# A change to a kernel

A Trainium2 kernel in raw Bass. Each change is traced through the code before it is run; then its result is given, and at the end why.

## The inputs

From the reference program:

~~~python
kernel_name = 'mk_xattn_ffn_d2_seqx_r8_34bc14'
~~~

The reference program's inputs, by name, type and shape:

~~~text
x: float32 [1, 1024, 128]
ctx_1024: float32 [1, 6404, 128]
mask_BxS2_ik0: int32 [1, 6404]
L0_xattn_Wq: float32 [128, 128]
L0_xattn_bq: float32 [128]
L0_xattn_Wk: float32 [128, 128]
L0_xattn_bk: float32 [128]
L0_xattn_Wv: float32 [128, 128]
L0_xattn_bv: float32 [128]
L0_ffn_norm_scale: float32 [128]
L0_ffn_wg: float32 [128, 16]
L0_ffn_bg: float32 [16]
L0_ffn_w1: float32 [16, 128, 256]
L0_ffn_b1: float32 [16, 256]
L0_ffn_w2: float32 [16, 128, 128]
L0_ffn_b2: float32 [16, 128]
L1_xattn_ln_l_w: float32 [128]
L1_xattn_ln_l_b: float32 [128]
L1_xattn_ln_c_w: float32 [128]
L1_xattn_ln_c_b: float32 [128]
L1_xattn_Wq: float32 [128, 1024]
L1_xattn_Wkv: float32 [128, 2048]
L1_xattn_Wo: float32 [1024, 128]
L1_xattn_bo: float32 [128]
L1_ffn_Wg: float32 [128, 8]
L1_ffn_We: float32 [8, 128, 128]
~~~

## The kernel

This version passes the check below. Parts that the changes do not touch are left out, as marked.

~~~python
import math
from contextlib import ExitStack
import concourse.bass as bass
from concourse import mybir
F32 = mybir.dt.float32
F16 = mybir.dt.float16
BF16 = mybir.dt.bfloat16
I32 = mybir.dt.int32
ALU = mybir.AluOpType
ACT = mybir.ActivationFunctionType
AX = mybir.AxisListType
P = 128
SQ = 1024
QT = SQ // P
SK = 6404
KT = -(-SK // P)
KC = -(-SK // 512)
KT4 = 4 * KC
KPAD = KT4 * P
LAST = SK - (KT - 1) * P
D = 128
H = 16
W0 = 8
QUADS = H // 4
D1 = 64
VW = 2 * D1 + 1
# ... lines 27 to 33 left out
EPS = 1e-5
LIMIT = 7.0
ALPHA = 1.702
MASKED = -10000.0
NO_KEY = -30000.0
CLIP = 11.0
SA = 16.0
SW = 256.0
SCORE = SA * SA
MASK_ROW = 24
MAX_ROW = 25
EXP_HI = math.exp(CLIP + SHIFT1)
EXP_LO = math.exp(-CLIP + SHIFT1)
WINDOW = 4
SPREAD = -MASKED - 200.0
ENTRY_SPREAD = 0.98 * SPREAD / 2 * SCORE / W0
C_ID = 0
C_ROWSEL = C_ID + P
C_NLOW_K = C_ROWSEL + 4
C_NLOW_Q = C_NLOW_K + 1
C_ADD_K = C_NLOW_Q + 1
C_ADD_Q = C_ADD_K + 1
C_MASKROW = C_ADD_Q + 1
C_TRI = C_MASKROW
C_LN = C_TRI + E0 * E0
C_VROW = C_LN + 4
C_N = C_VROW + 1
EW = 3 * P + 2
EWBUF = 4
ARENA = 39984
W1_AT = 18240
PROJ = 3 * KC + 2
AHEAD = 3
def build(nc, x, ctx, ctx_t, mask, consts, mask_sel, w0, b0, bv0, norm_scale, wg0, bg0, ew0, b2,
          ln1, w1, wo, bo, wg1, we1, out):
    with ExitStack() as stack:
        def sb(name, shape, dt):
            return stack.enter_context(nc.sbuf_tensor(name, shape, dt))
        def psum(name, shape, dt):
            return stack.enter_context(nc.psum_tensor(name, shape, dt))
        def sem(name):
            return stack.enter_context(nc.semaphore(name))
        cst = sb("cst", [P, C_N], F32)
        cn_hi = sb("cn_hi", [P, KPAD], F16)
        cn_lo = sb("cn_lo", [P, KPAD], F16)
        probs = sb("probs", [P, 2, SQ], F32)
        xres = sb("xres", [P, QT, D], F32)
        xhat = sb("xhat", [P, QT, D], F32)
        small = sb("small", [P, 1792], F32)
        arena = sb("arena", [P, ARENA], F32)
        class Region:
            def __init__(self, of, at=0):
                self.of, self.at = of, at
            def take(self, n, dt=F32):
                words = n if dt in (F32, I32) else -(-n // 2)
                v = self.of[:, self.at:self.at + words]
                self.at += words
                return v if dt == F32 else v.bitcast(dt)
        r = Region(arena)
        cT_hi = r.take(KPAD, F16)
        cT_lo = r.take(KPAD, F16)
        v0_at = r.at
        v0 = r.take(KT4 * H * (VW0 + 1), F16).rearrange("p (t h w) -> p t h w", h=H, w=VW0 + 1)
        w0_hi = r.take(2 * 512 + D, F16)
        w0_lo = r.take(2 * 512 + D, F16)
        xT_hi = r.take(SQ, F16)
        xT_lo = r.take(SQ, F16)
        msel = r.take(KC * P, F16)[0:KC, :]
        mask_rows = r.take(512, F16)[0:KC, :]
        qz_at = r.at
        qz = r.take(H * SQ, F16).rearrange("p (h n) -> p h n", h=H)
        ks_at = r.at
        ks = r.take(QUADS * KPAD, F16).rearrange("p (g n) -> p g n", g=QUADS)
        assert r.at <= ARENA
        r = Region(arena, ks_at)
        c_raw = r.take(KT4 * D).rearrange("p (t d) -> p t d", d=D)
        cT = r.take(KPAD)
        r = Region(arena, qz_at)
        xb = r.take(2 * 512).rearrange("p (b n) -> p b n", b=2)
        yf = r.take(2 * 512).rearrange("p (b n) -> p b n", b=2)
        cbn = r.take(KT4 * 6).rearrange("p (t s) -> p t s", s=6)
        r = Region(arena, v0_at)
        mask_i = r.take(512, I32)[0:KC, :]
        msel_f = r.take(KC * P)[0:KC, :]
        r = Region(arena)
        probs0 = [probs[:, 0, :], probs[:, 1, :], r.take(SQ), r.take(SQ)]
        plow0 = [r.take(SQ, F16), r.take(SQ, F16)]
        w0f = probs[:, :, :].rearrange("p b n -> p (b n)")[:, 0:2 * 512 + D]
        kf = probs[:, :, :].rearrange("p b (c n) -> p (b c) n", n=512)
        qtmp = xhat[:, 0:4, :].rearrange("p t d -> p (t d)").bitcast(F16)
        mp = probs[:, :, :].rearrange("p b n -> p (b n)")[:, 0:KC * H * QT].rearrange(
            "p (c h q) -> p c h q", h=H, q=QT)
        maxsel = xhat[:, :, :].rearrange("p (b t) d -> p b t d", b=2)
        h0 = xhat
        r = Region(arena)
        fT = r.take(SQ)
        ewb = r.take(EWBUF * EW).rearrange("p (b n) -> p b n", b=EWBUF)
        fab = r.take(7 * SQ)
        fa, fb, fsig = ([fab[:, (2 * i + j) * SQ:(2 * i + j + 1) * SQ] for j in range(2)] for i in range(3))
        fs = fab[:, 6 * SQ:7 * SQ]
        xn = r.take(QT * D).rearrange("p (t d) -> p t d", d=D)
        gT = r.take(SQ)[0:E0, :]
        b2s = r.take(D)[0:E0, :]
        nscale = r.take(D)
        wg0s = r.take(E0)
        bg0s = r.take(E0)
        bos = r.take(D)
        assert r.at <= W1_AT
        r = Region(arena, W1_AT)
        w1_hi = r.take(2 * H * P + H * D1, F16)
        w1_lo = r.take(2 * H * P + H * D1, F16)
        w1f_at = r.at
        w1f = r.take(2 * H * P + H * D1)
        r = Region(arena, w1f_at)
        wos = r.take(8 * D).rearrange("p (c n) -> p c n", c=8)
        we1s = r.take(E1 * D)
        xT1 = r.take(SQ)
        bo1 = r.take(D)
        wg1s = r.take(E1)
        r = Region(arena, w1f_at + 2 * H * P + H * D1)
        lat_hi = r.take(SQ, F16)
        lat_lo = r.take(SQ, F16)
        q1_hi = r.take(2 * SQ, F16).rearrange("p (b n) -> p b n", b=2)
        q1_lo = r.take(2 * SQ, F16).rearrange("p (b n) -> p b n", b=2)
        v1b = r.take(KT4 * (VW + 1), F16).rearrange("p (t w) -> p t w", w=VW + 1)
        probs1 = [probs[:, 0, :], probs[:, 1, :], r.take(SQ), r.take(SQ)]
        proj_f = r.take(4 * 256).rearrange("p (b n) -> p b n", b=4)
        acc_f = r.take(QT * VW).rearrange("p (q w) -> p q w", w=VW)
        acc_s = r.take(QT * D1).rearrange("p (q w) -> p q w", w=D1)
        assert r.at <= ARENA, r.at
        plow1 = [xhat[:, 4 * b:4 * b + 4, :].rearrange("p t d -> p (t d)").bitcast(F16) for b in range(2)]
        r = Region(arena)
        k1 = r.take(2 * KPAD, F16).rearrange("p (b n) -> p b n", b=2)
        v1a = r.take(KT4 * (VW + 1), F16).rearrange("p (t w) -> p t w", w=VW + 1)
        o1 = r.take(QT * H * D1).rearrange("p (t n) -> p t n", t=QT)
        assert r.at <= W1_AT, r.at
        v1 = [v1a, v1b]
        oT = arena[:, 0:8 * SQ].rearrange("p (c n) -> p c n", c=8)
        wk1_hi, wk1_lo = (w[:, 0:H * P].rearrange("p (h n) -> p h n", h=H) for w in (w1_hi, w1_lo))
        wq1_hi, wq1_lo = (w[:, H * P:2 * H * P].rearrange("p (h n) -> p h n", h=H) for w in (w1_hi, w1_lo))
# ... lines 174 to 187 left out
        mx = r.take(H * QT)
# ... lines 189 to 210 left out
        def rowsel(j):
            return cst[:, C_ROWSEL + j:C_ROWSEL + j + 1]
        S = psum("S", [P, 2, SQ], F32)
        A = psum("A", [P, 4, 512], F32)
        S4 = S[:, :, :].rearrange("p b (c n) -> p (b c) n", n=512)
        T4 = A[:, :, :]
        M4 = [S4[:, 0:2, :], S4[:, 2:4, :], T4[:, 0:2, :], T4[:, 2:4, :]]
        ld_cst = sem("ld_cst")
        ld_x = sem("ld_x")
# ... lines 220 to 245 left out
        k0_f = sem("k0_f")
        k0_hi = sem("k0_hi")
        k0_done = sem("k0_done")
        v0_psum = sem("v0_psum")
        v0_done = sem("v0_done")
        v0_hi = sem("v0_hi")
        v0_ones = sem("v0_ones")
        q0_psum = sem("q0_psum")
        q0_f = sem("q0_f")
        q0_done = sem("q0_done")
        bounds_ready = sem("bounds_ready")
        boundsT_ready = sem("boundsT_ready")
        window_ready = sem("window_ready")
        mx_psum = sem("mx_psum")
        mx_read = sem("mx_read")
        maxsel_ready = sem("maxsel_ready")
        maxT_ready = sem("maxT_ready")
        maxT_read = sem("maxT_read")
        scores_ready = [sem("scores_ready0"), sem("scores_ready1")]
        exp_done = [sem("exp_done0"), sem("exp_done1")]
        clipped = sem("clipped")
        low_ready = [sem("low_ready0"), sem("low_ready1")]
        pv_done = [sem("pv_done0"), sem("pv_done1")]
        acc_zero = sem("acc_zero")
        acc_read = sem("acc_read")
        acc_copied = sem("acc_copied")
        acc_rec = sem("acc_rec")
        acc_summed = sem("acc_summed")
        head_done = sem("head_done")
        v1_last = sem("v1_last")
        w1_split = sem("w1_split")
# ... lines 277 to 307 left out
        PIECE = KPAD // 4
        block = stack.enter_context(nc.Block())
        @block.sync
        def _(sp):
# ... lines 312 to 318 left out
            for dst, src in ((b2s, b2), (nscale, norm_scale), (wg0s, wg0), (bg0s, bg0)):
                sp.dma_start(dst, src).then_inc(ld_ffn0, 16)
            for b in range(EWBUF):
                sp.dma_start(ewb[:, b, :], ew0[b, :, :]).then_inc(ld_ew[b], 16)
# ... lines 323 to 329 left out
            for dst, src in ((wos, wo), (we1s, we1), (bo1, bo), (wg1s, wg1)):
                sp.dma_start(dst, src).then_inc(ld_end, 16)
            sp.wait_ge(out_ready, 1)
            sp.dma_start(out.rearrange("(t p) d -> p t d", p=P), xres[:, :, :]).then_inc(stored, 16)
# ... lines 334 to 337 left out
            def step(ins):
                steps[0] += 1
                ins.then_inc(pool_step, 1)
                pool.wait_ge(pool_step, steps[0])
            nc.gpsimd.memset(c_raw[:, KT - 1:KT4, :], 0.0).then_inc(raw_zeroed, 1)
            pool.sem_inc(cn_done, 2)
            def cn_low(c, b):
                n = bass.ds(512 * c, 512)
                pool.wait_ge(yf_ready, c + 3)
                pool.wait_ge(cn_done, c + 2)
                nc.gpsimd.tensor_tensor(cn_lo[:, n], yf[:, b, :], cn_hi[:, n], ALU.subtract).then_inc(cn_done, 1)
# ... lines 349 to 359 left out
            def low(n, o, f, h):
                pool.wait_ge(proj_done, n + 3)
                pool.wait_ge(proj_read, n + 2)
                nc.gpsimd.tensor_tensor(o, f, h, ALU.subtract).then_inc(proj_done, 1)
# ... lines 364 to 420 left out
        def act_sqrt(act, n, std, var):
            act.wait_ge(var_ready, n)
            nc.scalar.activation(std, var, ACT.Sqrt).then_inc(std_ready, 1)
        @block.scalar
        def _(act):
            for dst, src, s in ((w0f, w0, ld_w0), (b0s, b0, ld_b0), (bvs, bv0, ld_b0),
                                (mask_i, mask, ld_mask), (msel_f, mask_sel, ld_mask), (cT, ctx_t, ld_ctx_t)):
                act.dma_start(dst, src).then_inc(s, 16)
            act_sqrt(act, 1, xstd, xvar)
            act.wait_ge(hatT_ready, 1)
            nc.scalar.activation(xT_hi, S[:, 0, :], ACT.Copy, scale=SA).then_inc(hatT_copied, 1)
            act.wait_ge(ld_ctx_t, 16)
            for i in range(4):
                nc.scalar.activation(cT_hi[:, i * PIECE:(i + 1) * PIECE], cT[:, i * PIECE:(i + 1) * PIECE],
                                     ACT.Copy, scale=SA).then_inc(cT_hi_ready, 1)
            act_sqrt(act, 2, cstd, cvar)
            act.sem_inc(yf_ready, 2)
            def scaled(c, b):
                act.wait_ge(tr_done, c + 3)
                act.wait_ge(cn_done, c + 1)
                nc.scalar.activation(cn_hi[:, bass.ds(512 * c, 512)], S4[:, b, :], ACT.Identity, bias=ln1c[:, 3:4],
                                     scale=ln1c[:, 2:3])
                nc.scalar.activation(yf[:, b, :], S4[:, b, :], ACT.Identity, bias=ln1c[:, 3:4],
                                     scale=ln1c[:, 2:3]).then_inc(yf_ready, 1)
            with act.Fori(0, KC // 2) as i:
                for b in range(2):
                    scaled(2 * i + b, b)
            scaled(KC - 1, 0)
            for g in range(QUADS):
                act.wait_ge(q0_psum, g + 1)
                if g >= 2:
                    act.wait_ge(q0_done, g - 1)
                nc.scalar.activation(probs[:, g % 2, :], S[:, g % 2, :], ACT.Identity, bias=qkcol[:, g:g + 1],
                                     scale=SA / (SA * SW * math.sqrt(W0))).then_inc(q0_f, 1)
            act.sem_inc(k0_f, 4)
            act.sem_inc(exp_done[0], 2)
            def attention0(C0, NC):
                with act.Fori(0, NC) as c:
                    for g in range(QUADS):
                        act.wait_ge(k0_psum, 4 * c + g + 1)
                        act.wait_ge(k0_done, 4 * c + g + 1)
                        nc.scalar.activation(kf[:, g, :], S4[:, g, :], ACT.Identity, bias=qkcol[:, QUADS + g:QUADS + g + 1],
                                             scale=1.0 / SW).then_inc(k0_f, 1)
                    for u in range(4):
                        act.wait_ge(v0_psum, 4 * c + u + 1)
                        nc.scalar.activation(v0[:, 4 * (C0 + c) + u, :, W0:2 * W0],
                                             T4[:, u, 0:D].rearrange("p (h w) -> p h w", w=W0),
                                             ACT.Copy, scale=1.0 / SW).then_inc(v0_hi, 1)
                nc.scalar.preload_act_table(ACT.Exp)
                act.wait_ge(mx_read, 4 * NC * H + 4)
                act.wait_ge(maxT_read, 8)
                with act.Fori(0, NC * H) as n:
                    for u in range(4):
                        g = 4 * n + u
                        act.wait_ge(scores_ready[0], g + 1)
                        act.wait_ge(pv_done[0], g + 1)
                        nc.scalar.activation(probs0[u], S[:, u % 2, :], ACT.Exp, scale=1.0 / SCORE)\
                            .then_inc(exp_done[0], 1)
            act.wait_ge(q0_done, QUADS)
            act.wait_ge(window_ready, 1)
            with act.If(act.value_load(window[0:1, :], min_val=0, max_val=1) > 0):
                attention0(KC - WINDOW, WINDOW)
            with act.Else():
                attention0(0, KC)
            act_sqrt(act, 3, xstd, xvar)
# ... lines 486 to 493 left out
            with act.Fori(0, E0 // EWBUF) as i:
                for b in range(EWBUF):
# ... lines 496 to 503 left out
                    act.wait_ge(a_ready, e + 1)
                    nc.scalar.activation(fsig[b % 2], fa[b % 2], ACT.Sigmoid, scale=ALPHA).then_inc(sig_ready, 1)
            act_sqrt(act, 5, xstd, xvar)
            act_sqrt(act, 6, xstd, xvar)
            act.wait_ge(hatT_ready, 3)
            nc.scalar.activation(probs[:, 0, :], S[:, 0, :], ACT.Identity, bias=ln1c[:, 1:2],
                                 scale=ln1c[:, 0:1]).then_inc(latf_ready, 1)
            nc.scalar.preload_act_table(ACT.Exp)
            def evacuate(n, out_hi, scale, width, at, bank, rows=P):
                act.wait_ge(proj_psum, n + 1)
                src = T4[0:rows, bank, 0:width]
                f = proj_f[0:rows, :, :].rearrange("p b n -> p (b n)")[:, at:at + width]
                nc.scalar.activation(out_hi, src if len(out_hi.shape) == 2 else src.rearrange(
                    "p (t w) -> p t w", w=D1), ACT.Copy, scale=scale).then_inc(proj_hi, 1)
                nc.scalar.activation(f, src, ACT.Copy, scale=scale).then_inc(proj_read, 1)
            def k1_slot(n, c, half, b, bank):
                act.wait_ge(proj_done, n + 3 - half)
                evacuate(n, k1[:, b, bass.ds(512 * c + 256 * half, 256)], 1.0 / SW, 256, 256 * half,
                         bank)
            def v1_slot(n, c, b, last, bank):
# ... lines 524 to 531 left out
                nc.scalar.activation(o[0:LAST, 4 * c + 2, D1:2 * D1], T4[0:LAST, bank, 2 * D1:3 * D1], ACT.Copy,
                                     scale=1.0 / SW).then_inc(proj_hi, 1)
                nc.scalar.activation(proj_f[:, 2, 0:3 * D1], T4[:, bank, 0:3 * D1], ACT.Copy,
                                     scale=1.0 / SW).then_inc(proj_read, 1)
            def q1_slot(n, half, b, bank):
                act.wait_ge(proj_done, n + 3)
                evacuate(n, q1_hi[:, b, half * 512:half * 512 + 512], 1.0 / SW, 512, 0, bank)
            def slots1(h, b, c, u, first=None, last=False, early=False):
                n = h * PROJ + 3 * c + (2 if first is None else first)
                bank = 3 - u if early else 3
                if u < 2:
                    k1_slot(n + u, c, u, b, bank)
                elif u == 2:
                    v1_slot(n + 2, c, b, last, bank)
                elif first is not None:
                    q1_slot(n + 3, first, b, bank)
            def exp1(g, u):
                act.wait_ge(scores_ready[1], g + 1)
                act.wait_ge(pv_done[1], g + 1)
                nc.scalar.activation(probs1[u % 4], S[:, u % 2, :], ACT.Exp, bias=shift1,
                                     scale=1.0 / (SCORE * math.sqrt(D1))).then_inc(exp_done[1], 1)
            def copy_sums(h):
                act.wait_ge(pv_done[1], (h + 1) * KT4 + 4)
                act.wait_ge(head_done, h + 1)
                for k in range(3):
                    q = slice(3 * k, min(3 * k + 3, QT))
                    w = (q.stop - q.start) * VW
                    last = nc.scalar.copy(acc_f[:, q, :], T4[:, k, 0:w].rearrange("p (q w) -> p q w", w=VW))
                last.then_inc(acc_copied, 1)
            def head1(h, hb, first_head=False, last_head=False):
                def chunk(c, first=None, last=False):
                    for u in range(4):
                        if first == 0 and u == 0 and not first_head:
                            copy_sums(h - 1)
                        if not last_head:
                            slots1(h + 1, 1 - hb, c, u, first, last)
                        if not (last and last_head and u >= 4 - AHEAD):
                            exp1(h * KT4 + 4 * c + u + AHEAD, u + AHEAD)
# ... lines 570 to 603 left out
        def _(pe):
            def transposes(n, src, dst):
                pe.wait_ge(hat_ready, n)
                for t in range(QT):
                    last = nc.tensor.transpose(dst[:, t * P:(t + 1) * P], src[:, t, :], ident)
                last.then_inc(hatT_ready, 1)
            def split_product(o, l_hi, l_lo, r_hi, r_lo, **kw):
                nc.tensor.matmul(o, l_hi, r_hi, start=True, stop=False, **kw)
                nc.tensor.matmul(o, l_lo, r_hi, start=False, stop=False, **kw)
                return nc.tensor.matmul(o, l_hi, r_lo, start=False, stop=True, **kw)
# ... lines 614 to 617 left out
            def ctx_transposes(c, b):
                pe.wait_ge(xb_ready, c + 1)
                pe.wait_ge(yf_ready, c + 1)
                for u in range(4):
                    last = nc.tensor.transpose(S4[:, b, u * P:(u + 1) * P], xb[:, b, u * P:(u + 1) * P], ident)
                last.then_inc(tr_done, 1)
# ... lines 624 to 639 left out
            def hi(p, q):
                return p[:, q * P:(q + 1) * P].bitcast(BF16)[:, 1::2]
# ... lines 642 to 645 left out
            def attention0(C0, NC):
                pe.wait_ge(cT_hi_ready, 5)
                with pe.Fori(0, NC) as c:
                    for g in range(QUADS):
                        pe.wait_ge(k0_f, 4 * c + g + 1)
                        chunk = bass.ds(512 * (C0 + c), 512)
                        w = slice(512 + g * P, 512 + (g + 1) * P)
                        nc.tensor.matmul(S4[:, g, :], w0_hi[:, w], cT_hi[:, chunk], start=True, stop=False)
                        nc.tensor.matmul(S4[:, g, :], w0_lo[:, w], cT_hi[:, chunk], start=False, stop=False)
                        nc.tensor.matmul(S4[:, g, :], w0_hi[:, w], cT_lo[:, chunk], start=False, stop=False)
                        nc.tensor.matmul(S4[:, g, :], msel[:, bass.ds(P * (C0 + c), P)], mask_rows, start=False,
                                         stop=True).then_inc(k0_psum, 1)
                    for u in range(4):
                        pe.wait_ge(v0_done, 4 * c + u + 1)
                        tile = bass.ds(512 * (C0 + c) + u * P, P)
                        nc.tensor.matmul(T4[:, u, 0:D], cT_hi[:, tile], w0_hi[:, 1024:1024 + D], start=True, stop=False)
                        nc.tensor.matmul(T4[:, u, 0:D], cT_hi[:, tile], w0_lo[:, 1024:1024 + D], start=False, stop=False)
                        nc.tensor.matmul(T4[:, u, 0:D], cT_lo[:, tile], w0_hi[:, 1024:1024 + D], start=False,
                                         stop=True).then_inc(v0_psum, 1)
                pe.wait_ge(k0_done, 4 * NC + 4)
                with pe.Fori(0, H) as h:
                    with pe.Fori(0, NC) as c:
                        for k in range(4):
                            pe.wait_ge(mx_read, (h * NC + c) * 4 + k + 1)
                            for m in range(2):
                                last = nc.tensor.matmul(M4[k][:, m, :], qz[:, h, (2 * k + m) * P:(2 * k + m + 1) * P],
                                                        ks[:, h // 4, bass.ds(512 * (C0 + c), 512)], start=True, stop=True)
                            last.then_inc(mx_psum, 1)
                for n in range(8):
                    pe.wait_ge(maxsel_ready, n + 1)
                    if n >= 4:
                        pe.wait_ge(maxT_read, n - 3)
                    for u in range(4):
                        last = nc.tensor.transpose(S4[:, n % 4, u * P:(u + 1) * P], maxsel[:, n % 2, u, :], ident)
                    last.then_inc(maxT_ready, 1)
                def scores0(g, u, quad, h, t):
                    pe.wait_ge(exp_done[0], g + 1)
                    for half in range(2):
                        last = nc.tensor.matmul(S[:, u % 2, half * 512:half * 512 + 512], ks[:, quad, bass.ds(P * t, P)],
                                                qz[:, h, half * 512:half * 512 + 512], start=True, stop=True)
                    last.then_inc(scores_ready[0], 1)
                def pv0(g, u, h, t, a):
                    pe.wait_ge(low_ready[0], g + 1)
                    for q in range(QT):
                        o = T4[:, a, q * VW0:(q + 1) * VW0]
                        nc.tensor.matmul(o, hi(probs0[u], q), v0[:, t, h, 0:VW0], start=False, stop=False,
                                         skip_group_check=True)
                        last = nc.tensor.matmul(o[:, W0:VW0], plow0[u % 2][:, q * P:(q + 1) * P], v0[:, t, h, W0:VW0],
                                                start=False, stop=False, skip_group_check=True)
                    last.then_inc(pv_done[0], 1)
                pe.sem_inc(pv_done[0], 4)
                pe.wait_ge(maxT_read, 8)
                pe.wait_ge(v0_done, 4 * NC + 4)
                pe.wait_ge(v0_ones, 1)
                for u in range(AHEAD):
                    scores0(u, u, 0, 0, 4 * C0 + u)
                def quad0(quad, last_quad):
                    for j in range(4):
                        h = quad * 4 + j
                        def chunk(c, last):
                            for u in range(4):
                                g = 4 * (h * NC + c) + u
                                t = 4 * (C0 + c) + u
                                if not last or u < 4 - AHEAD:
                                    scores0(g + AHEAD, u + AHEAD, quad, h, t + AHEAD)
                                elif j < 3 or not last_quad:
                                    scores0(g + AHEAD, u + AHEAD, quad + (j == 3), h + 1, 4 * C0 + u + AHEAD - 4)
                                if not last and u == 0:
                                    pe.wait_ge(acc_zero, h + 1)
                                pv0(g, u, h, t, j % 2)
                        with pe.Fori(0, NC - 1) as c:
                            chunk(c, False)
                        chunk(NC - 1, True)
                with pe.Fori(0, QUADS - 1) as quad:
                    quad0(quad, False)
# ... lines 721 to 742 left out
            def expert_h(e, b, i):
                pe.wait_ge(ld_ew[b], 16 * i + 16)
                pe.wait_ge(h_read, e + 1)
                for ab in range(2):
                    for half in range(2):
                        n = slice(half * 512, half * 512 + 512)
                        last = nc.tensor.matmul(S[:, ab, n], ewb[:, b, ab * P:(ab + 1) * P], fT[:, n],
                                                start=True, stop=True)
                last.then_inc(h_ready, 1)
            def expert_y(e, b):
                pe.wait_ge(s_ready, e + 3)
                pe.wait_ge(y_added, e + 1)
                for t in range(QT):
                    last = nc.tensor.matmul(T4[:, t // 4, (t % 4) * P:(t % 4 + 1) * P], fs[:, t * P:(t + 1) * P],
                                            ewb[:, b, 2 * P:3 * P], start=True, stop=True)
                last.then_inc(y_ready, 1)
# ... lines 759 to 773 left out
            def free_bank(n, u, early):
                if not early:
                    pe.wait_ge(proj_read, n + 1)
                elif isinstance(n, int) and n < 3:
                    pe.wait_ge(proj_read, 1)
                else:
                    pe.wait_ge(proj_read, n - 1)
                return T4[:, 3 - u if early else 3, :]
            def k1_slot(h, n, c, half, early):
                bank = free_bank(n, half, early)
                k = bass.ds(512 * c + 256 * half, 256)
                split_product(bank[:, 0:256], wk1_hi[:, h, :], wk1_lo[:, h, :], cn_hi[:, k], cn_lo[:, k])\
                    .then_inc(proj_psum, 1)
            def v1_slot(h, n, c, last, early):
                bank = free_bank(n, 2, early)
                for u in range(3 if last else 4):
                    t = bass.ds(512 * c + P * u, P)
                    o = bank[:, u * D1:(u + 1) * D1]
                    nc.tensor.matmul(o, cn_hi[:, t], wv1_hi[:, h, :], start=(u == 0), stop=False, skip_group_check=True)
                    nc.tensor.matmul(o, cn_hi[:, t], wv1_lo[:, h, :], start=False, stop=False, skip_group_check=True)
                    end = nc.tensor.matmul(o, cn_lo[:, t], wv1_hi[:, h, :], start=False, stop=True,
                                           skip_group_check=True)
                end.then_inc(proj_psum, 1)
            def q1_slot(h, n, half, early):
                bank = free_bank(n, 3, early)
                k = slice(half * 512, half * 512 + 512)
                split_product(bank, wq1_hi[:, h, :], wq1_lo[:, h, :], lat_hi[:, k], lat_lo[:, k])\
                    .then_inc(proj_psum, 1)
            def slots1(h, c, u, first=None, last=False, early=False):
                n = h * PROJ + 3 * c + (2 if first is None else first)
                if u < 2:
                    k1_slot(h, n + u, c, u, early)
                elif u == 2:
                    v1_slot(h, n + 2, c, last, early)
                elif first is not None:
                    q1_slot(h, n + 3, first, early)
            def scores1(g, u, hb, t):
                pe.wait_ge(exp_done[1], g + 1)
                for half in range(2):
                    n = slice(half * 512, half * 512 + 512)
                    k = k1[:, hb, bass.ds(P * t, P)]
                    nc.tensor.matmul(S[:, u % 2, n], k, q1_hi[:, hb, n], start=True, stop=False)
                    last = nc.tensor.matmul(S[:, u % 2, n], k, q1_lo[:, hb, n], start=False, stop=True)
                last.then_inc(scores_ready[1], 1)
            def pv1(g, u, hb, t, first):
                pe.wait_ge(low_ready[1], g + 1)
                for q in range(QT):
                    at = (q % 3) * VW
                    o = T4[:, q // 3, at:at + VW]
                    nc.tensor.matmul(o, hi(probs1[u], q), v1[hb][:, t, 0:VW], start=(first and q % 3 == 0),
                                     stop=False, skip_group_check=True)
                    last = nc.tensor.matmul(o[:, D1:VW], plow1[u % 2][:, q * P:(q + 1) * P], v1[hb][:, t, D1:VW],
                                            start=False, stop=False, skip_group_check=True)
                last.then_inc(pv_done[1], 1)
# ... lines 828 to 895 left out
        def _(dve):
            steps = [0]
            norms = [0]
            def step(ins):
                steps[0] += 1
                ins.then_inc(dve_step, 1)
                dve.wait_ge(dve_step, steps[0])
            def finish_stats(st, tmp, mean, var):
                step(nc.vector.tensor_tensor(mean, st[:, :, 1], st[:, :, 4], ALU.add))
                step(nc.vector.tensor_tensor(tmp, st[:, :, 1], st[:, :, 4], ALU.subtract))
                step(nc.vector.tensor_scalar(mean, mean, 0.5, None, ALU.mult))
                step(nc.vector.tensor_scalar(tmp, tmp, 0.5, None, ALU.mult))
                step(nc.vector.tensor_tensor(tmp, tmp, tmp, ALU.mult))
                step(nc.vector.tensor_tensor(var, st[:, :, 2], st[:, :, 5], ALU.add))
                step(nc.vector.tensor_scalar(var, var, 1.0 / D, EPS, ALU.mult, ALU.add))
                return nc.vector.tensor_tensor(var, var, tmp, ALU.add)
            def row_stats(src):
                for t in range(QT):
                    last = nc.vector.bn_stats(bst[:, t, :], src[:, t, :])
                step(last)
            def rsqrt_var(ins, std, out_rstd):
                norms[0] += 1
                ins.then_inc(var_ready, 1)
                dve.wait_ge(std_ready, norms[0])
                step(nc.vector.reciprocal(out_rstd, std))
            def layer_norm(src, dst, ready=None):
                row_stats(src)
                rsqrt_var(finish_stats(bst, stat[:, 0:QT], xmean, xvar), xstd, xrstd)
                for t in range(QT):
                    last = nc.vector.tensor_scalar(dst[:, t, :], src[:, t, :], xmean[:, t:t + 1], xrstd[:, t:t + 1],
                                                   ALU.subtract, ALU.mult)
                if ready:
                    last.then_inc(ready, 1)
                else:
                    step(last)
# ... lines 931 to 959 left out
            def normalized(c, b):
                dve.wait_ge(tr_done, c + 1)
                for u in range(4):
                    t = 4 * c + u
                    last = nc.vector.tensor_scalar(xb[:, b, u * P:(u + 1) * P], c_raw[:, t, :], cmean[:, bass.ds(t, 1)],
                                                   crstd[:, bass.ds(t, 1)], ALU.subtract, ALU.mult)
                last.then_inc(xb_ready, 1)
# ... lines 967 to 976 left out
            for g in range(QUADS):
# ... lines 978 to 981 left out
                step(nc.vector.scalar_tensor_tensor(out=qtmp, in0=qtmp, scalar=cst[:, C_NLOW_Q:C_NLOW_Q + 1],
                                                    in1=probs[:, g % 2, :], op0=ALU.mult, op1=ALU.add))
                nc.vector.tensor_reduce(qbound[:, g:g + 1], qtmp, AX.X, ALU.max, apply_absolute_value=True)
                for j in range(4):
                    last = nc.vector.tensor_scalar(qz[:, 4 * g + j, :], qtmp, rowsel(j), None, ALU.mult)
                last.then_inc(q0_done, 1)
            dve.wait_ge(q0_done, QUADS)
            step(nc.vector.tensor_reduce(decide[:, 0:1], qbound, AX.X, ALU.max))
            nc.vector.tensor_scalar(bounds[:, 3:4], decide[:, 0:1], cst[:, C_VROW:C_VROW + 1], None, ALU.mult)\
                .then_inc(bounds_ready, 1)
            dve.wait_ge(boundsT_ready, 1)
            for j, (start, end, op) in enumerate(((0, KC - WINDOW, ALU.max), (KC - WINDOW, KC, ALU.max),
                                                  (P, 2 * P, ALU.add), (2 * P, 3 * P, ALU.max),
                                                  (3 * P, 4 * P, ALU.max))):
                last = nc.vector.tensor_reduce(decide[0:1, j:j + 1], S4[0:1, 0, start:end], AX.X, op)
            step(last)
            before, inside, weighted, bias, query, key, x_ok, y_ok = (decide[0:1, j:j + 1] for j in range(8))
# ... lines 999 to 1005 left out
            def attention0(C0, NC):
                dve.wait_ge(cT_hi_ready, 4)
                n = slice(512 * C0, 512 * (C0 + NC))
                nc.vector.scalar_tensor_tensor(out=cT_lo[:, n], in0=cT[:, n], scalar=SA, in1=cT_hi[:, n],
                                               op0=ALU.mult, op1=ALU.subtract).then_inc(cT_hi_ready, 1)
                dve.wait_ge(cT_hi_ready, 5)
                with dve.Fori(0, NC) as c:
                    n = bass.ds(512 * (C0 + c), 512)
                    for g in range(QUADS):
                        dve.wait_ge(k0_f, 4 * c + g + 5)
                        nc.vector.tensor_copy(ks[:, g, n], kf[:, g, :]).then_inc(k0_hi, 1)
                    for g in range(QUADS):
                        dve.wait_ge(k0_hi, 4 * c + g + 1)
                        nc.vector.scalar_tensor_tensor(out=ks[:, g, n], in0=ks[:, g, n], scalar=cst[:, C_NLOW_K:C_NLOW_K + 1],
                                                       in1=kf[:, g, :], op0=ALU.mult, op1=ALU.add).then_inc(k0_done, 1)
                    for u in range(4):
                        v = v0[:, 4 * (C0 + c) + u, :, :]
                        dve.wait_ge(v0_hi, 4 * c + u + 1)
                        nc.vector.scalar_tensor_tensor(out=v[:, :, 0:W0], in0=T4[:, u, 0:D].rearrange("p (h w) -> p h w", w=W0),
                                                       scalar=1.0 / SW, in1=v[:, :, W0:2 * W0], op0=ALU.mult,
                                                       op1=ALU.subtract).then_inc(v0_done, 1)
                dve.wait_ge(k0_done, 4 * NC + 4)
                step(nc.vector.memset(probs[:, :, :], -3.0e38))
                dve.sem_inc(mx_read, 4)
                with dve.Fori(0, H) as h:
                    with dve.Fori(0, NC) as c:
                        for k in range(4):
                            dve.wait_ge(mx_psum, (h * NC + c) * 4 + k + 1)
                            nc.vector.tensor_reduce(mp[:, c, h, 2 * k:2 * k + 2], M4[k], AX.X, ALU.max)\
                                .then_inc(mx_read, 1)
                dve.wait_ge(mx_read, 4 * NC * H + 4)
                step(nc.vector.tensor_reduce(mx, mp.rearrange("p c h q -> p (h q) c"), AX.X, ALU.max))
                step(nc.vector.memset(maxsel, 0.0))
                for n in range(8):
                    g, half = n // 2, n % 2
                    if n >= 2:
                        dve.wait_ge(maxT_ready, n - 1)
                    m = mx[:, 4 * g * QT:4 * (g + 1) * QT].rearrange("p (j q) -> p q j", j=4)[:, 4 * half:4 * half + 4, :]
                    nc.vector.tensor_scalar(maxsel[:, n % 2, :, MAX_ROW::32], m, -1.0 / SCORE, SHIFT0, ALU.mult, ALU.add)\
                        .then_inc(maxsel_ready, 1)
                    dve.wait_ge(maxT_ready, n + 1)
                    for j in range(4):
                        o = qz[:, 4 * g + j, half * 512:half * 512 + 512]
                        last = nc.vector.scalar_tensor_tensor(out=o, in0=S4[:, n % 4, :], scalar=rowsel(j), in1=o,
                                                              op0=ALU.mult, op1=ALU.add)
                    last.then_inc(maxT_read, 1)
                for a in range(2):
                    nc.vector.memset(T4[:, a, 0:QT * VW0], 0.0).then_inc(acc_zero, 1)
                def low0(g, u):
                    dve.wait_ge(exp_done[0], g + 3)
                    dve.wait_ge(pv_done[0], g + 3)
                    nc.vector.tensor_tensor(plow0[u % 2], probs0[u], probs0[u].bitcast(BF16)[:, 1::2], ALU.subtract)\
                        .then_inc(low_ready[0], 1)
                def lows0(h, c):
                    for u in range(4):
                        low0(4 * (h * NC + c) + u, u)
                def output0(h, a):
                    acc = T4[:, a, 0:QT * VW0].rearrange("p (q w) -> p q w", w=VW0)
                    o = h0[:, :, bass.ds(W0 * h, W0)]
                    dve.wait_ge(pv_done[0], (h + 1) * (4 * NC) + 4)
                    dve.wait_ge(acc_read, 5 * h + 1)
                    nc.vector.tensor_scalar(rec, acc[:, :, 2 * W0], SA, None, ALU.mult).then_inc(acc_read, 1)
# ... lines 1068 to 1074 left out
                def head0(h, a, last_head=False):
                    with dve.Fori(1, NC) as c:
                        lows0(h, c)
                    if not last_head:
                        lows0(h + 1, 0)
                    output0(h, a)
                dve.sem_inc(acc_read, 1)
                lows0(0, 0)
                with dve.Fori(0, H // 2 - 1) as pair:
# ... lines 1084 to 1146 left out
            def expert_clips(e, b):
                dve.wait_ge(a_raw, e + 1)
                nc.vector.tensor_scalar(fa[b], fa[b], LIMIT, None, ALU.min).then_inc(a_ready, 1)
                dve.wait_ge(h_read, e + 2)
                nc.vector.tensor_scalar(fb[b], fb[b], LIMIT, -LIMIT, ALU.min, ALU.max).then_inc(b_ready, 1)
            def expert_s(e, b):
                dve.wait_ge(sig_ready, e + 1)
                nc.vector.tensor_tensor(fsig[b], fsig[b], fa[b], ALU.mult).then_inc(glu_done, 1)
                dve.wait_ge(glu_done, e + 3)
                dve.wait_ge(b_ready, e + 1)
                nc.vector.scalar_tensor_tensor(out=fs, in0=fb[b], scalar=1.0, in1=fsig[b], op0=ALU.add, op1=ALU.mult)\
                    .then_inc(s_ready, 1)
            def expert_add(e):
                dve.wait_ge(y_ready, e + 1)
                for t in range(QT):
                    last = nc.vector.scalar_tensor_tensor(out=xres[:, t, :], in0=y8[:, t, :],
                                                          scalar=gate[:, t, bass.ds(e, 1)], in1=xres[:, t, :],
                                                          op0=ALU.mult, op1=ALU.add)
                last.then_inc(y_added, 1)
# ... lines 1166 to 1190 left out
            step(nc.vector.tensor_copy(lat_hi, probs[:, 0, :]))
            nc.vector.tensor_tensor(lat_lo, probs[:, 0, :], lat_hi, ALU.subtract).then_inc(hatT_copied, 2)
            dve.sem_inc(proj_read, 1)
            dve.sem_inc(head_done, 1)
            def clip(g, u):
                dve.wait_ge(exp_done[1], g + 3)
                nc.vector.tensor_scalar(probs1[u % 4], probs1[u % 4], EXP_HI, EXP_LO, ALU.min, ALU.max)\
                    .then_inc(clipped, 1)
            def low1(g, u):
                dve.wait_ge(clipped, g + 1)
                dve.wait_ge(pv_done[1], g + 3)
                nc.vector.tensor_tensor(plow1[u % 2], probs1[u], probs1[u].bitcast(BF16)[:, 1::2], ALU.subtract)\
                    .then_inc(low_ready[1], 1)
            def head1(h, first_head=False, last_head=False):
                def chunk(c, last=False):
                    for u in range(4):
                        g = h * KT4 + 4 * c + u
                        if not (last and last_head and u == 3):
                            clip(g + 1, u + 1)
                        low1(g, u)
# ... lines 1211 to 1216 left out
            def reciprocals(h):
                dve.wait_ge(acc_copied, h + 1)
                nc.vector.tensor_scalar(rec, acc_f[:, :, 2 * D1], SA, None, ALU.mult).then_inc(acc_rec, 1)
                dve.wait_ge(acc_rec, 2 * h + 1)
                nc.vector.reciprocal(rec, rec).then_inc(acc_rec, 1)
# ... lines 1222 to 1260 left out
def kernel(**inputs):
# ... lines 1262 to 1266 left out
    def rows0(w):
        t = np.zeros((D, H, 4, W0), f32)
        t[:, :, 0:3, :] = w.T.reshape(D, H, 1, W0)
        return t.reshape(D, H * 32)
    def col0(b):
        t = np.zeros((H, 4, W0), f32)
        t[:, 0:3, :] = b.reshape(H, 1, W0)
        return t.reshape(QUADS, P).T
    def twice(w):
        t = np.zeros((D, H, 2, D1), f32)
        t[...] = w.reshape(D, H, 1, D1)
        return t.reshape(D, H * 2 * D1)
    def bcast(v):
        return np.broadcast_to(v, (P, v.shape[-1]))
# ... lines 1281 to 1329 left out
    args = {k: nc.dram_tensor(f"in_{k}", v.shape, mybir.dt.from_np(v.dtype), kind="ExternalInput").ap()
            for k, v in arrays.items()}
    out = nc.dram_tensor("out_x", (SQ, D), F32, kind="ExternalOutput").ap()
# ... lines 1333 to 1336 left out
~~~

## The check

Each version is built for the chip and then run in the instruction-level simulator with its race detector on. The run must end, and the outputs must be finite and agree with the reference within bounds. A version can fail by a data race, a semaphore race, a deadlock, NaN or inf, wrong values, a read of memory that it has not written, or a refusal by the build. The simulator fills memory that was never written with NaN and refuses most reads of bytes that still belong to an earlier tile. The race detector takes semaphore waits and drains, with what follows from them, as order. Queue order serves between TensorE's matmuls and transposes, except in the row-tile case below; on another engine it does not order a compute instruction's write after an earlier compute instruction's read, whatever the distance. It also counts as data races, when nothing orders them, two engines on one PSUM bank and 32-partition quadrant, reads included; two matmuls from different row tiles of one tiling mode into one bank and quadrant; and two Pool instructions in which different Q7 cores both read or both write the same 16 partitions, the cores being counted from each operand's start partition. A wait on an engine's compute instruction covers its earlier compute instructions. Most reads of SBUF or PSUM bytes last written under another tensor's name are refused, padding included.

## Change 1, to the kernel above

~~~diff
--- before.py
+++ after.py
@@ -60,6 +60,7 @@
 C_N = C_VROW + 1
 EW = 3 * P + 2
 EWBUF = 4
+COPIED = 3
 ARENA = 39984
 W1_AT = 18240
 PROJ = 3 * KC + 2
@@ -121,8 +122,11 @@
         w0f = probs[:, :, :].rearrange("p b n -> p (b n)")[:, 0:2 * 512 + D]
         kf = probs[:, :, :].rearrange("p b (c n) -> p (b c) n", n=512)
         qtmp = xhat[:, 0:4, :].rearrange("p t d -> p (t d)").bitcast(F16)
-        mp = probs[:, :, :].rearrange("p b n -> p (b n)")[:, 0:KC * H * QT].rearrange(
-            "p (c h q) -> p c h q", h=H, q=QT)
+        mp = probs[:, :, :].rearrange("p b n -> p (b n)")[:, 0:KC * H * 2].rearrange(
+            "p (c h q) -> p c h q", h=H, q=2)
+        r = Region(arena)
+        mstage = r.take(COPIED * SQ, F16).rearrange("p (k n) -> p k n", k=COPIED)
+        mtop = [r.take(COPIED * SQ, F16).rearrange("p (k n) -> p k n", k=COPIED) for _ in range(2)]
         maxsel = xhat[:, :, :].rearrange("p (b t) d -> p b t d", b=2)
         h0 = xhat
         r = Region(arena)
@@ -258,6 +262,9 @@
         window_ready = sem("window_ready")
         mx_psum = sem("mx_psum")
         mx_read = sem("mx_read")
+        mx_copied = sem("mx_copied")
+        mx_folded = sem("mx_folded")
+        mx_top = sem("mx_top")
         maxsel_ready = sem("maxsel_ready")
         maxT_ready = sem("maxT_ready")
         maxT_read = sem("maxT_read")
@@ -467,7 +474,21 @@
                                              T4[:, u, 0:D].rearrange("p (h w) -> p h w", w=W0),
                                              ACT.Copy, scale=1.0 / SW).then_inc(v0_hi, 1)
                 nc.scalar.preload_act_table(ACT.Exp)
-                act.wait_ge(mx_read, 4 * NC * H + 4)
+                act.sem_inc(mx_copied, COPIED)
+                def copied(h, c, k, dst):
+                    act.wait_ge(mx_psum, (h * NC + c) * 4 + k + 1)
+                    nc.scalar.activation(dst[:, k, :], M4[k].rearrange("p m n -> p (m n)"), ACT.Copy,
+                                         scale=1.0 / SCORE).then_inc(mx_copied, 1)
+                with act.Fori(0, H // 2) as pair:
+                    for a in range(2):
+                        h = 2 * pair + a
+                        act.wait_ge(mx_top, 2 * h + 2)
+                        for k in range(COPIED):
+                            copied(h, 0, k, mtop[a])
+                        with act.Fori(1, NC) as c:
+                            for k in range(COPIED):
+                                act.wait_ge(mx_folded, (h * (NC - 1) + c - 1) * COPIED + k + 1)
+                                copied(h, c, k, mstage)
                 act.wait_ge(maxT_read, 8)
                 with act.Fori(0, NC * H) as n:
                     for u in range(4):
@@ -666,7 +687,10 @@
                 with pe.Fori(0, H) as h:
                     with pe.Fori(0, NC) as c:
                         for k in range(4):
-                            pe.wait_ge(mx_read, (h * NC + c) * 4 + k + 1)
+                            if k < COPIED:
+                                pe.wait_ge(mx_copied, (h * NC + c) * COPIED + k + 1)
+                            else:
+                                pe.wait_ge(mx_read, h * NC + c + 1)
                             for m in range(2):
                                 last = nc.tensor.matmul(M4[k][:, m, :], qz[:, h, (2 * k + m) * P:(2 * k + m + 1) * P],
                                                         ks[:, h // 4, bass.ds(512 * (C0 + c), 512)], start=True, stop=True)
@@ -1026,15 +1050,36 @@
                                                        op1=ALU.subtract).then_inc(v0_done, 1)
                 dve.wait_ge(k0_done, 4 * NC + 4)
                 step(nc.vector.memset(probs[:, :, :], -3.0e38))
-                dve.sem_inc(mx_read, 4)
-                with dve.Fori(0, H) as h:
-                    with dve.Fori(0, NC) as c:
-                        for k in range(4):
-                            dve.wait_ge(mx_psum, (h * NC + c) * 4 + k + 1)
-                            nc.vector.tensor_reduce(mp[:, c, h, 2 * k:2 * k + 2], M4[k], AX.X, ALU.max)\
-                                .then_inc(mx_read, 1)
-                dve.wait_ge(mx_read, 4 * NC * H + 4)
-                step(nc.vector.tensor_reduce(mx, mp.rearrange("p c h q -> p (h q) c"), AX.X, ALU.max))
+                dve.sem_inc(mx_read, 1)
+                dve.sem_inc(mx_folded, COPIED)
+                dve.sem_inc(mx_top, 4)
+                mxh = mx.rearrange("p (h q) -> p h q", q=QT)
+                def direct(h, c):
+                    dve.wait_ge(mx_psum, (h * NC + c) * 4 + COPIED + 1)
+                    nc.vector.tensor_reduce(mp[:, c, h, :], M4[COPIED], AX.X, ALU.max).then_inc(mx_read, 1)
+                with dve.Fori(0, H // 2) as pair:
+                    for a in range(2):
+                        h = 2 * pair + a
+                        direct(h, 0)
+                        with dve.Fori(1, NC) as c:
+                            for k in range(COPIED):
+                                n = (h * (NC - 1) + c - 1) * COPIED + k
+                                dve.wait_ge(mx_copied, (h * NC + c) * COPIED + k + COPIED + 1)
+                                dve.wait_ge(mx_folded, n + 1)
+                                nc.vector.tensor_tensor(mtop[a][:, k, :], mtop[a][:, k, :], mstage[:, k, :], ALU.max)\
+                                    .then_inc(mx_folded, 1)
+                            direct(h, c)
+                        dve.wait_ge(mx_folded, (h + 1) * (NC - 1) * COPIED + COPIED)
+                        top = mtop[a].rearrange("p k (m n) -> p (k m) n", n=512)
+                        nc.vector.tensor_tensor(top[:, :, 0:256], top[:, :, 0:256], top[:, :, 256:512], ALU.max)\
+                            .then_inc(mx_top, 1)
+                        dve.wait_ge(mx_top, 2 * h + 5)
+                        nc.vector.tensor_reduce(mxh[:, h, 0:2 * COPIED], top[:, :, 0:256], AX.X, ALU.max)\
+                            .then_inc(mx_top, 1)
+                dve.wait_ge(mx_read, NC * H + 1)
+                dve.wait_ge(mx_top, 2 * H + 4)
+                nc.vector.tensor_scalar(mxh[:, :, 0:2 * COPIED], mxh[:, :, 0:2 * COPIED], SCORE, None, ALU.mult)
+                step(nc.vector.tensor_reduce(mxh[:, :, 2 * COPIED:], mp.rearrange("p c h q -> p h q c"), AX.X, ALU.max))
                 step(nc.vector.memset(maxsel, 0.0))
                 for n in range(8):
                     g, half = n // 2, n % 2
~~~

### Trace

1. The diff, in order.
- `COPIED = 3`.
- `mp` shrinks to two columns per (c, h). `mstage` and `mtop[0..1]` are taken from arena word 0 in F16.
- New semaphores `mx_copied`, `mx_folded`, `mx_top`.
- ACT `attention0`: the wait on `mx_read` goes. A `sem_inc(mx_copied, COPIED)` and a copy loop from `M4[0..2]` to `mtop`/`mstage` come in.
- PE: the wait before each `M4[k]` becomes `mx_copied` for k=0,1,2 and `mx_read` for k=3.
- DVE: `mx_read` is seeded by 1, `mx_folded` by 3, `mx_top` by 4. Folds, a halving max, a reduce per head and a final rescale replace three of the four reduces per chunk.

2. Sizes. SK=6404 gives KT=51, KC=13, KT4=52, KPAD=6656. NC is 4 or 13. `mp` holds 13·16·2 = 416 words of `probs`, all set by `memset(probs[:, :, :], -3.0e38)`. Chunks above NC keep -3e38 and lose the max. `mstage` is words 0-1535, `mtop[0]` 1536-3071, `mtop[1]` 3072-4607. `cT_hi` is words 0-3327 and `cT_lo` 3328-6655, so all three lie over them.

3. Can ACT overwrite `cT_hi`/`cT_lo` while PE still reads them? The first copy waits on `mx_psum >= 1`. That increment is on a PE matmul issued after every k0 and v0 projection, and matmuls complete in program order by the Trainium skill's TensorE page. This closes. The bytes stay under the name `arena`.

4. Later users of the same words are `probs0[2]`, `probs0[3]` (0-2047) and `plow0` (2048-3071). ACT's Exp waits on `maxT_read >= 8`, a DVE increment after all folds. DVE's own `plow0` writes follow its waits on `mx_top` 2H+4 = 36, and the `mx_copied` waits cover ACT's writes. Closed.

5. Counts of `mx_copied`, seed 3. PE at (h,c,k) waits 3(h·NC+c)+k+1. At (0,0,0..2): 1, 2, 3, met by the seed. At (0,1,0): 4, the copy of (0,0,0). At (15,NC-1,2): 48·NC, which needs every copy up to the one before in bank pair 2. DVE waits 3(h·NC+c)+k+4, which is the copy (h,c,k) itself. For (0,1,0) that is 7, so `mtop[0]` slot 0 (count 4) is also complete.

6. Counts of `mx_folded`, seed 3. ACT at c=1, k=0 of head 0 waits 1; at c=2, k=0 it waits 4, the fold that read `mstage` slot 0. The end-of-head wait (h+1)(NC-1)·3+3 is the full count. `mx_top`, seed 4: ACT waits 2 at h=0, 4 at h=1, 6 at h=2, and 6 is reached by head 0's reduce. DVE waits 5 between the halving and the reduce of head 0. Each slot is reused only after its reader.

7. Is there a cycle? DVE folds chunk 1 before `direct(h, 1)`. Those folds need `mx_copied` for chunk 1, for which PE needs k=3 of chunk 0, which waits `mx_read >= 1`, the seed. PE at (0,1,3) waits 2, from `direct(0, 0)`, issued before the folds. No cycle.

8. Operands. ACT and DVE may read PSUM; F16 outputs go to SBUF. Each DVE instruction has at most one PSUM input. `top[:, :, 0:256]` is [P,6,256]. The 4-D view `p h q c` has output [P,16,2]. Logits scaled by 1/SCORE, with -10000 or -30000 masks, stay inside fp16, and the max only shifts the exponent. No refusal or inf is visible.

9. Now the first use of each bank pair by PE after the projections. Before, all four first waits were on `mx_read`, seeded by `dve.sem_inc(mx_read, 4)` after `step(nc.vector.memset(probs[:, :, :], -3.0e38))`. That stood behind DVE's last v0 reads of `T4[:, u, 0:D]`. For k<3 the seed now comes from ACT: `act.sem_inc(mx_copied, COPIED)`. Who still orders DVE's reads ahead of PE's writes?

10. `M4[0]` and `M4[1]` are S4 banks 0-3. Their last readers are ACT's `k0_f` activations. DVE waits on `k0_f` before writing `ks`, and PE waits `k0_done >= 4 * NC + 4`. Total `k0_done` is the implied seed of 4 (the wait 1 at c=0 and the final 4·NC+4 agree with it) plus 4·NC. S4 is ordered.

11. `M4[2] = T4[:, 0:2, :]`. In the last projection chunk PE writes `T4[:, u, 0:D]`, ACT reads it (`v0_hi`), and DVE reads it in `scalar_tensor_tensor(out=v[:, :, 0:W0], in0=T4[:, u, 0:D]...)`, incrementing `v0_done`. PE's waits on `v0_done` in that loop end at 4(NC-1)+3+1 = 4·NC (52 for NC=13, or 16 for NC=4). With a seed of 4 this covers chunk NC-2 only. The wait for 4·NC+4 stands later in PE, before `scores0`.

12. Could `k0_done` cover it? DVE issues the four `k0_done` instructions of a chunk before its four v0 instructions, so 4·NC+4 is reached with the last chunk's T4 reads still ahead. Could `mx_copied` cover it? ACT increments after its last v0 activation, and the highest waits before that are `v0_psum >= 4·NC` and `k0_done >= 4·NC`. ACT never waits on `v0_done`. So PE at h=0, c=0, k=2 meets `mx_copied >= 3` with no order after DVE's last reads of T4 banks 0 and 1.

13. The k=3 wait, `mx_read >= 1`, would order those reads, but it comes after the k=2 matmuls in PE's queue. `M4[3]` (T4 banks 2, 3) is therefore safe and `M4[2]` is not. The write covers columns 0-511 of both banks on all partitions, and the read covers columns 0-127. This is a write after read on the same bytes and the same bank and quadrant. In addition, a bare `sem_inc` behind ACT's activations is, by the Trainium skill's PSUM page on sequencer instructions, no completion signal, so ACT's own last reads of T4 rest on it too.

14. Do left-out lines matter? The projection loops and the start of the max loops are printed in full for PE, ACT and DVE. The gaps in `attention0` lie in later parts, and the seeds follow from the printed counts.

15. After the max loops, PE's transposes into `S4[:, n % 4]` wait `maxsel_ready`, behind DVE's waits for all copies and reduces. `acc_zero` memsets on T4 come after `mx_top` and `mx_read`, hence after all reads. These hold.

16. Weighing: the new semaphore counts, arena aliases and operands hold. The handover of T4 banks 0 and 1 from the value projection to the max matmuls has lost its order. Since the missing edge exists on every schedule, the detector should report a PE write against a DVE read in PSUM, ahead of any value comparison.

Verdict before the run: it fails with a data race (chance of passing: 4 in 100).

### Result

The version failed with a data race.

~~~text
PsumBankConflict: PSUM bank conflict (core 0): PE WRITE(A) and the earlier Activation READ(A) both use PSUM bank 4, partitions 0-31, and nothing orders them: the earlier instruction is Activation instruction #72 and engine PE is only synchronized with Activation instructions through #71.
Prior Instruction I-997 : ACT Activation out=[dt.float16@arena_set:R[Activation_tmp_995][[79968, 128], [18, 16], [1, 8]]] in=[dt.float32@A_set:[[2048, 128], [1, 128]], 0, 0.00390625, 0] func=ActivationFunctionType.Copy  update:S[v0_hi]++1
Current Instruction I-2880 :  PE Matmult out=[dt.float32@A_set:[[2048, 128], [1, 512]]] in=[dt.float16@arena_set:R[PE_tmp_2836][[79968, 128], [1, 512]], dt.float16@arena_set:R[PE_tmp_2878][[79968, 128], [1, 128]]] start_tensor_calc=True stop_tensor_calc=True tile_size=(128, 128) tile_position=(0, 0) 
~~~

## Trying a fix

Steps 11 to 13 found it. PE I-2880 is the `M4[2]` write into bank 4; ACT #72 (I-997, `v0_hi`) is a last-chunk read of `T4[:, 0, 0:D]`. PE needs `v0_done >= 4 * NC + 4` before the max loops; DVE's `v0_hi` waits make that cover both readers.

~~~diff
--- before.py
+++ after.py
@@ -685,4 +685,5 @@
                                          stop=True).then_inc(v0_psum, 1)
                 pe.wait_ge(k0_done, 4 * NC + 4)
+                pe.wait_ge(v0_done, 4 * NC + 4)
                 with pe.Fori(0, H) as h:
                     with pe.Fori(0, NC) as c:
~~~

The full `v0_done` count stands behind DVE's last T4 reads, and through `v0_hi` behind ACT's, so all four banks are free. DVE's value steps need only projections that PE has already issued, so no cycle arises, and the count is the one PE already waits for before `scores0`. The remaining risk is a second fault in the fp16 maxima or in the new handovers; their recounted totals hold. Chance of passing: 88 in 100.

The patched version passed the check.

The run confirms that the missing order is there and that no second fault shows in the simulator; the patched version was not run on a chip. The patch cures the fault. It also holds back the first `M4[0]` and `M4[1]` matmuls, which do not touch T4, so their overlap with the last value reads is given up. PE's later wait for the same count, before `scores0`, now adds nothing.

## Why change 1 failed

A write into a reused PSUM bank needs an order after all other engines' reads of the preceding phase in the same bank and quadrant. Before the change, `dve.sem_inc(mx_read, 4)` gave it: it came after a waited memset, behind DVE's v0 reads and, through their `v0_hi` waits, behind ACT's. The Trainium skill's PSUM page says that a bare sequencer increment is no completion signal, so the ACT seed could not replace it.

A chip is exposed too: the PSUM page reports wrong reads and an error when TensorE writes and ScalarE or VectorE reads meet in one bank and quadrant. Whether they overlap here is not run.

The trace in hindsight. Steps 11 to 13 decided it, and they hold.

Step 16 is false in its pair: "a PE write against a DVE read in PSUM". The message names an Activation read. Step 13 had that reader, "ACT's own last reads of T4 rest on it too", but as an addition. The DVE read lacked the same edge, yet no message reports it.

The seed of `v0_done` stands in no printed line; step 11 inferred 4 from the final wait. The result settles that a bare `sem_inc` does not cover ACT's earlier activations. The patched version supports the counts and aliases of steps 3 to 8 in the simulator only.

To carry over. When a bank's free signal moves to another engine's semaphore, check that its initial `sem_inc`, or another wait that stands before the bank's first write, is ordered after the last readers from the preceding phase, on every engine that reads the bank. A bare `sem_inc` behind ScalarE activations gives no such order.
